# A change to a kernel

A Trainium2 kernel in raw Bass. Each change is traced through the code before it is run; then its result is given, and at the end why.

## The inputs

The reference program's inputs, by name, type and shape:

~~~text
x: float32 [16, 128, 128]
cond_1024: float32 [16, 128]
ctx_768: float32 [16, 128, 96]
L0_xcond_ln1_w: float32 [128]
L0_xcond_ln1_b: float32 [128]
L0_xcond_g1_w: float32 [128, 128]
L0_xcond_g1_b: float32 [128]
L0_xcond_b1_w: float32 [128, 128]
L0_xcond_b1_b: float32 [128]
L0_xcond_ln2_w: float32 [128]
L0_xcond_ln2_b: float32 [128]
L0_xcond_g2_w: float32 [128, 128]
L0_xcond_g2_b: float32 [128]
L0_xcond_b2_w: float32 [128, 128]
L0_xcond_b2_b: float32 [128]
L0_xcond_sa_wq: float32 [128, 1024]
L0_xcond_sa_wkv: float32 [128, 2048]
L0_xcond_sa_wo: float32 [1024, 128]
L0_xcond_sa_bo: float32 [128]
L0_xcond_ca_lnc_w: float32 [96]
L0_xcond_ca_lnc_b: float32 [96]
L0_xcond_ca_wq: float32 [128, 1024]
L0_xcond_ca_wkv: float32 [96, 2048]
L0_xcond_ca_wo: float32 [1024, 128]
L0_xcond_ca_bo: float32 [128]
L0_xcond_ff_w1: float32 [128, 512]
L0_xcond_ff_b1: float32 [512]
L0_xcond_ff_w2: float32 [512, 128]
L0_xcond_ff_b2: float32 [128]
L1_xcond_W_ada: float32 [128, 768]
L1_xcond_b_ada: float32 [768]
L1_xcond_W_qkv: float32 [128, 384]
L1_xcond_b_qkv: float32 [384]
L1_xcond_W_proj: float32 [128, 128]
L1_xcond_b_proj: float32 [128]
L1_xcond_W_ctx: float32 [96, 128]
L1_xcond_b_ctx: float32 [128]
L1_xcond_W_q: float32 [128, 128]
L1_xcond_W_k: float32 [128, 128]
L1_xcond_W_v: float32 [128, 128]
L1_xcond_W_out: float32 [128, 128]
L1_xcond_b_out: float32 [128]
L1_xcond_W_fc1: float32 [128, 512]
L1_xcond_b_fc1: float32 [512]
L1_xcond_W_fc2: float32 [512, 128]
L1_xcond_b_fc2: float32 [128]
L2_xcond_n1_w: float32 [128, 256]
L2_xcond_n1_b: float32 [256]
L2_xcond_n2_w: float32 [128, 256]
L2_xcond_n2_b: float32 [256]
L2_xcond_n3_w: float32 [128, 256]
L2_xcond_n3_b: float32 [256]
L2_xcond_q1: float32 [128, 1024]
L2_xcond_k1: float32 [128, 1024]
L2_xcond_v1: float32 [128, 1024]
L2_xcond_o1_w: float32 [1024, 128]
L2_xcond_o1_b: float32 [128]
L2_xcond_q2: float32 [128, 1024]
L2_xcond_k2: float32 [96, 1024]
L2_xcond_v2: float32 [96, 1024]
L2_xcond_o2_w: float32 [1024, 128]
L2_xcond_o2_b: float32 [128]
L2_xcond_ff_w1: float32 [128, 1024]
L2_xcond_ff_b1: float32 [1024]
L2_xcond_ff_w2: float32 [512, 128]
L2_xcond_ff_b2: float32 [128]
L3_xcond_adaln_w: float32 [1152, 128]
L3_xcond_adaln_b: float32 [1152]
L3_xcond_qn_w: float32 [8]
L3_xcond_qn_b: float32 [8]
L3_xcond_kn_w: float32 [8]
L3_xcond_kn_b: float32 [8]
L3_xcond_ca_in_w: float32 [384, 128]
L3_xcond_ca_in_b: float32 [384]
L3_xcond_ca_out_w: float32 [128, 128]
L3_xcond_ca_out_b: float32 [128]
L3_xcond_cond_w: float32 [128, 96]
L3_xcond_cond_b: float32 [128]
L3_xcond_w1: float32 [512, 128]
L3_xcond_w3: float32 [512, 128]
L3_xcond_w2: float32 [128, 512]
~~~

## The kernel

This version passes the check below. Parts that the changes do not touch are left out, as marked.

~~~python
import concourse.bass as bass
from concourse import mybir
from contextlib import ExitStack
import numpy as np
S, N, D, CD = 16, 128, 128, 96
H, DH, HD = 16, 64, 8
MID = H * DH
BANKS, BANK = 8, 512
T4 = 4
STREAMS = 4
KIND = ["rope", "rope", "ff", "small", "small", "ff", "flat", "flat", "ff", "small", "small", "ff"]
CROSS = [False, True, False] * 4
LAST = len(KIND) - 1
EPS = [1e-5] * 3 + [1e-6] * 3 + [1e-5] * 3 + [1e-6] * 3
EPS_CTX = 1e-5
EPS_HEAD = 1e-6
MODPAIR = [0, 0, 1, 2, 3, 4, 5, 6, 7, 8, 9, 10]
NMOD = 11
L2_FF, L3_SELF, L3_CROSS, L3_FF = 8, 9, 10, 11
VEC = {n: i for i, n in enumerate(
    ["ln1_w", "ln1_b", "ln2_w", "ln2_b"]
    + [f"raw{i}" for i in range(22)]
    + [f"ff1_0_{t}" for t in range(4)] + ["bq1", "bk1", "bctx", "bv1"] + [f"fc1_{t}" for t in range(4)]
    + [f"ff1_2_{t}" for t in range(8)] + ["qn_w", "qn_b", "kn_w", "kn_b", "bq3", "bk3", "bcond", "bv3"])}
ROW = {n: i for i, n in enumerate(
    ["o0", "o1", "o2", "o3", "o4", "o5", "o6", "o7", "o8", "o10", "g0", "g1", "g2"])}
OUT_ROW = ["o0", "o1", "o2", "o3", "o4", "o5", "o6", "o7", "o8", None, "o10", None]
CONST, _c = {}, 0
for _n, _w in [("ident", 128), ("center", 128), ("mean8", H), ("spread", 128), ("gather", 128), ("rowmask", 4),
               ("colmask", 512), ("cosq", 64), ("sinq", 64), ("cosk", 64), ("sink", 64), ("neghalf", 1)]:
    CONST[_n] = slice(_c, _c + _w)
    _c += _w
NCONST = _c
PE, DVE, ACTE, POOL = "TensorE", "VectorE", "ScalarE", "GpSimd"
REACH = {PE: 0.25, DVE: 0.13, ACTE: 0.2, POOL: 0.1}
TABLE_LOAD = 1.3
REFILL = 0.1
AGE = 30.0
SPARE = 2
OWN = ("PV", "PJ", "D", "O0", "O1")
def vec(n):
    return n / 960 + 0.065
def steps_of(b, s):
    k = KIND[b]
    out = []
    def add(engine, step, cost, *after, fills=(), empties=None):
        out.append(((engine, step, b, s), cost, [a if len(a) == 4 else (*a, b, s) for a in after], fills, empties))
    before = [(DVE, "sum", b - 1, s)] if b else [(DVE, "sum", LAST, s - STREAMS)] if s >= STREAMS else []
# ... lines 49 to 62 left out
    if k in ("rope", "flat"):
# ... lines 64 to 68 left out
        for n in ("Q0", "K0", "Q1", "K1"):
            add(PE, n, 0.89, (DVE, "T"), *([source] if n[0] == "K" else []), fills=(n,))
            if k == "rope":
                turned = n[0] + "T" + n[1]
                add(DVE, n, 1.26, (PE, n), empties=n)
                add(POOL, "R" + n, 1.24, (DVE, n))
                add(PE, turned, 0.44, (POOL, "R" + n), fills=(turned,))
                add(ACTE, turned, 0.48, (PE, turned), empties=turned)
            else:
                add(DVE, n, vec(512), (PE, n), empties=n)
        for i in range(2):
            add(PE, f"V{i}", 0.87, source, (DVE, "T"), fills=(f"V{i}",))
            add(ACTE, f"V{i}", 0.48, (PE, f"V{i}"), empties=f"V{i}")
        for i in range(2):
            q = [(ACTE, f"{n}T{i}") if k == "rope" else (DVE, f"{n}{i}") for n in "QK"]
            add(PE, f"S{2 * i}", 1.09, *q, fills=(f"S{2 * i}", f"S{2 * i + 1}"))
    elif k == "small":
        if b == L3_SELF:
            add(PE, "HC", 0.22, (DVE, "T"), fills=("HC",))
# ... lines 88 to 131 left out
        add(DVE, "sum", 0.22 if b < L3_SELF else 0.5, (PE, "D"), total, empties="D")
        return out
    for g in range(4):
        add(DVE, f"max{g}", vec(512), (PE, "S0" if k == "small" else f"S{g // 2 * 2}"))
        add(ACTE, f"exp{g}", 1.38, (DVE, f"max{g}"), empties=f"S{g}")
        add(DVE, f"rcp{g}", 0.08, (ACTE, f"exp{g}"))
        add(POOL, f"prob{g}", 1.0, (DVE, f"rcp{g}"))
# ... lines 139 to 148 left out
        return out
    for i in range(2):
        turned = [(turns_on(b, g), f"PT{g}") for g in (2 * i, 2 * i + 1)]
        add(PE, f"O{i}", 1.1, *turned, (ACTE, f"V{i}"), fills=(f"O{i}",))
        add(ACTE, f"O{i}", 0.48, (PE, f"O{i}"), empties=f"O{i}")
        add(PE, f"PJ{i}", 0.9, (ACTE, f"O{i}"), *([(PE, "PJ0")] if i else []), fills=() if i else ("PJ",))
    add(DVE, "sum", 0.22, (PE, "PJ1"), total, empties="PJ")
    return out
def turns_on(b, g):
    return ACTE if KIND[b] == "rope" and g % 2 else DVE
def table_of(key):
    engine, step, b, _ = key
    if engine != ACTE or not (step[0] == "U" or step[:3] == "exp"):
        return None
    return {2: "gelu", 5: "gelu_tanh", 8: "gelu"}.get(b, "exp")
def schedule():
    cost, after, fills, empties, users, way = {}, {}, {}, {}, {}, {}
# ... lines 166 to 172 left out
    stack = list(after)
# ... lines 174 to 187 left out
    end, bank_of, table = {}, {}, "exp"
# ... lines 189 to 209 left out
        _, key, start, banks = best
        e, _, b, s = key
        switch = table_of(key) not in (None, table)
        table = table_of(key) or table
# ... lines 214 to 218 left out
        for unit, i in zip(fills[key], banks):
# ... lines 220 to 229 left out
ORDER, BANK_OF, FILLS, MODELLED = schedule()
UNIT, _turns = {}, [0] * BANKS
# ... lines 232 to 234 left out
        UNIT[_key[2], _key[3], _n] = (_bank, _turns[_bank])
        _turns[_bank] += 1
SETUP = [1] + [0] * (BANKS - 1)
SIGNAL_OF = {
# ... lines 239 to 241 left out
def signal_of(engine, step, b):
    if (engine, step) in SIGNAL_OF:
        return SIGNAL_OF[engine, step]
    if engine == DVE and step[:3] in ("max", "rcp"):
        return step[:3]
    if engine == POOL:
        return "prob" if step[0] == "p" else "rotated"
    if engine == DVE and step == "sum" and L3_SELF <= b < LAST:
        return "sum"
    if engine == ACTE and step == "U0" and b == L3_FF:
        return "tanh"
    return None
AT, _total = {}, {}
for _engine in ORDER:
    for _, _step, _b, _s in ORDER[_engine]:
# ... lines 257 to 260 left out
ROPED = [_key for _key in ORDER[DVE] if KIND[_key[2]] == "rope" and _key[1] in ("Q0", "Q1", "K0", "K1")]
ROPE_GROUP = {"Q0": 0, "K0": 1, "Q1": 2, "K1": 3}
WEIGHTS = ["wq0", "wk0", "wv0", "wo0", "cq0", "ck0", "cv0", "co0", "f10", "f20",
# ... lines 264 to 266 left out
FIRST_USE = {"w": 0, "c": 1, "f": 2}
def part_of(name):
    layer = int(name[-1])
    return FIRST_USE[name[0]] if layer == 0 else 2 + layer
PARTS = 6
PART_COUNT = [sum(part_of(n) == i for n in WEIGHTS) for i in range(PARTS)]
PART_OF_BLOCK = {0: 0, 1: 1, 2: 2, 3: 3, 6: 4, 9: 5}
def tile_of(g, j):
    return DH * (g % 2), T4 * (g // 2) + j
def build(nc, x, ctx, ctx_t, cond_t, vecs, lnc, rows, consts, setup_w, w, out):
    fp32 = mybir.dt.float32
    ALU = mybir.AluOpType
    ACT = mybir.ActivationFunctionType
    AX = mybir.AxisListType.X
    stack = ExitStack()
    with stack:
        def sb(name, *shape):
            return stack.enter_context(nc.sbuf_tensor(name, list(shape), fp32))
        def sem(name):
            return stack.enter_context(nc.semaphore(name))
        W = {n: sb("w_" + n, *a.shape) for n, a in w.items()}
        C = sb("consts", 128, NCONST)
        V = sb("vecs", 128, len(VEC))
        LNC = sb("lnc", CD, 2)
        R = sb("rows", 128, len(ROW) * D)
# ... lines 292 to 297 left out
        prod = sb("prod", 128, 2, BANK)
        def each(name, *shape):
            return [sb(f"{name}{p}", *shape) for p in range(STREAMS)]
        ctxT = each("ctxT", CD, N)
        X = each("X", N, D)
# ... lines 303 to 305 left out
        hT = each("hT", D, N)
        kvT = each("kvT", D, N)
# ... lines 308 to 314 left out
        qT = each("qT", 128, H // 2, N)
        kT = each("kT", 128, H // 2, N)
        VV = each("VV", N, MID)
        E = each("E", N, H, N)
        flat = lambda t: t.rearrange("p a b -> p (a b)")
# ... lines 320 to 335 left out
        ps = stack.enter_context(nc.psum_tensor("ps", [128, BANKS, BANK], fp32))
        bank_full = [sem(f"bank_full{b}") for b in range(BANKS)]
        bank_drained = [sem(f"bank_drained{b}") for b in range(BANKS)]
# ... lines 339 to 343 left out
        ctxT_loaded = [sem(f"ctxT_loaded{p}") for p in range(STREAMS)]
# ... lines 345 to 351 left out
        signal = {n: sem(n + "_ready") for n in sorted(_total)}
        def bank(u, a=0, b=BANK):
            return ps[:, u[0], a:b]
        def c(name):
            return C[:, CONST[name]]
        def v(name):
            return V[:, VEC[name]:VEC[name] + 1]
        def row(name, n=1):
            return R[:, ROW[name] * D:(ROW[name] + n) * D]
        def filled(u):
            return SETUP[u[0]] + u[1] + 1
        def emptied(u):
            return SETUP[u[0]] + u[1] + 1
        def vacant(u):
            return SETUP[u[0]] + u[1]
        def sum_unit(b, s):
            return UNIT[b, s, "D" if KIND[b] == "ff" else "PJ"]
        waited = {}
        def fresh(eng, semaphore, count):
            covered = waited.get((eng, semaphore.name), 0) >= count
            if not covered:
                waited[eng, semaphore.name] = count
            return not covered
        block = stack.enter_context(nc.Block())
        @block.sync
        def _(sp):
            def load(s):
                p = s % STREAMS
                sp.dma_start(xin[p], x[s]).then_inc(x_loaded[p], 16)
                sp.dma_start(cin[p], ctx[s]).then_inc(x_loaded[p], 16)
                sp.dma_start(ctxT[p][:, :], ctx_t[s]).then_inc(ctxT_loaded[p], 16)
            sp.dma_start(condT[:, :], cond_t).then_inc(cond_loaded, 16)
            sp.dma_start(V[:, :], vecs).then_inc(cond_loaded, 16)
            sp.dma_start(stage["mod_lin"], setup_w["mod_lin"]).then_inc(mod_loaded, 16)
            sp.dma_start(stage["mod_silu"], setup_w["mod_silu"]).then_inc(mod_loaded, 16)
            sp.dma_start(C[:, :], consts).then_inc(small_loaded, 16)
            sp.dma_start(LNC[:, :], lnc).then_inc(small_loaded, 16)
            for s in range(STREAMS):
                load(s)
            sp.dma_start(R[:, :], rows.partition_broadcast(128)).then_inc(small_loaded, 16)
            for n in WEIGHTS:
                sp.dma_start(W[n][:], w[n]).then_inc(part_loaded[part_of(n)], 16)
            for _, step, b, s in ORDER[DVE]:
                if step == "sum" and b == L3_CROSS and s + STREAMS < S:
                    count = AT["sum", "sum", b, s]
                    if fresh(sp, signal["sum"], count):
                        sp.wait_ge(signal["sum"], count)
                    load(s + STREAMS)
                elif step == "sum" and b == LAST:
                    p = s % STREAMS
                    sp.wait_ge(out_ready[p], s // STREAMS + 1)
                    sp.dma_start(out[s], X[p][:, :]).then_inc(out_done[p], 16)
            for p in range(STREAMS):
                sp.wait_ge(out_done[p], 16 * len(range(p, S, STREAMS)))
        @block.tensor
        def _(pe):
# ... lines 408 to 421 left out
            def step_of(step, b, s):
# ... lines 423 to 432 left out
                if step == "T":
                    count = AT["norm", "norm", b, s]
                    if fresh(pe, signal["norm"], count):
                        pe.wait_ge(signal["norm"], count)
                    nc.tensor.transpose(bank(u, 0, N), xn[p][:, :], c("ident")).then_inc(bank_full[u[0]], 1)
                    if b in PART_OF_BLOCK:
                        part = PART_OF_BLOCK[b]
                        if fresh(pe, part_loaded[part], 16 * PART_COUNT[part]):
                            pe.wait_ge(part_loaded[part], 16 * PART_COUNT[part])
                elif step == "CT":
                    nc.tensor.transpose(ps[0:CD, u[0], 0:N], cn[p][:, :], c("ident")).then_inc(bank_full[u[0]], 1)
                elif step == "C":
                    unit = UNIT[b - 1, s, "T"]
                    if fresh(pe, bank_drained[unit[0]], emptied(unit)):
                        pe.wait_ge(bank_drained[unit[0]], emptied(unit))
                    if fresh(pe, ctxT_loaded[p], 16 * (s // STREAMS + 1)):
                        pe.wait_ge(ctxT_loaded[p], 16 * (s // STREAMS + 1))
                    mm(bank(u, 0, N), W["ctx1" if b == 4 else "cond3"][:, :], ctxT[p][:, :],
                       start=True, stop=True).then_inc(bank_full[u[0]], 1)
                elif step == "G":
                    mm(bank(u, 0, 3 * D), siluT[:, s:s + 1].broadcast_to([128, N]), W["gate3"][:, :],
                       start=True, stop=True).then_inc(bank_full[u[0]], 1)
                elif step in ("Q0", "Q1", "K0", "K1"):
                    i = int(step[1])
                    unit = UNIT[b, s, "T"]
                    if fresh(pe, bank_drained[unit[0]], emptied(unit)):
                        pe.wait_ge(bank_drained[unit[0]], emptied(unit))
                    of_context = step[0] == "K" and CROSS[b]
                    wt = W[f"{wide}{step[0].lower()}{layer}"]
                    if k == "rope":
                        if of_context:
                            unit = UNIT[b, s, "CT"]
                            if fresh(pe, bank_drained[unit[0]], emptied(unit)):
                                pe.wait_ge(bank_drained[unit[0]], emptied(unit))
                        mm(bank(u), kvT[p][0:CD, :] if of_context else hT[p][:, :], wt[:, i * BANK:(i + 1) * BANK],
                           start=True, stop=True).then_inc(bank_full[u[0]], 1)
                    else:
                        if of_context:
                            if fresh(pe, ctxT_loaded[p], 16 * (s // STREAMS + 1)):
                                pe.wait_ge(ctxT_loaded[p], 16 * (s // STREAMS + 1))
                        for j in range(T4):
                            t = T4 * i + j
                            last = mm(bank(u, j * N, (j + 1) * N), wt[:, t * 128:(t + 1) * 128],
                                      ctxT[p][:, :] if of_context else hT[p][:, :], start=True, stop=True)
                        last.then_inc(bank_full[u[0]], 1)
                elif step in ("V0", "V1"):
                    i = int(step[1])
                    unit = UNIT[b, s, "T"]
# ... lines 481 to 488 left out
                    elif b == 7:
                        if fresh(pe, ctxT_loaded[p], 16 * (s // STREAMS + 1)):
                            pe.wait_ge(ctxT_loaded[p], 16 * (s // STREAMS + 1))
                        src = ctxT[p][:, :]
                    mm(bank(u), src, W[f"{wide}v{layer}"][:, i * BANK:(i + 1) * BANK],
                       start=True, stop=True).then_inc(bank_full[u[0]], 1)
                elif step in ("U0", "U1"):
                    unit = UNIT[b, s, "T"]
# ... lines 497 to 508 left out
                elif step == "VAR":
                    count = AT["squares", "squares", b, s]
                    if fresh(pe, signal["squares"], count):
                        pe.wait_ge(signal["squares"], count)
                    mm(bank(u, 0, H), hsq[p], c("mean8"), start=True, stop=True).then_inc(bank_full[u[0]], 1)
                elif step == "RS":
                    count = AT["factors", "factors", b, s]
                    if fresh(pe, signal["factors"], count):
                        pe.wait_ge(signal["factors"], count)
                    mm(bank(u, 0, N), hsq[p], c("ident"), start=True, stop=True).then_inc(bank_full[u[0]], 1)
                elif step in ("Q", "K", "V"):
                    unit = UNIT[b, s, "T"]
# ... lines 521 to 528 left out
                    if b == L3_SELF:
                        mm(bank(u, 0, D), hT[p][:, :], c("spread"), start=True, stop=True).then_inc(bank_full[u[0]], 1)
                    else:
                        wt = W[{3: "qkv1", 4: "cqkv1", 10: "cqkv3"}[b]]
# ... lines 533 to 536 left out
                            i = "QK".index(step)
                            mm(bank(u, 0, N), wt[:, i * D:(i + 1) * D], src[:, :], start=True, stop=True)\
                                .then_inc(bank_full[u[0]], 1)
                elif step[:2] in ("QT", "KT"):
                    n = step[0] + step[2]
                    count = AT["rotated", "R" + n, b, s]
                    if fresh(pe, signal["rotated"], count):
                        pe.wait_ge(signal["rotated"], count)
                    for j in range(T4):
                        last = nc.tensor.transpose(bank(u, j * N, (j + 1) * N), E[p][:, T4 * ROPE_GROUP[n] + j, :], c("ident"))
                    last.then_inc(bank_full[u[0]], 1)
                elif step[0] == "S" and k == "small":
                    if b == L3_SELF:
                        count = AT["keys", "keys", b, s]
# ... lines 551 to 560 left out
                        q0 = 32 * r
                        mm(bank(unit), qT[p][q0:q0 + 32, 0, :], kT[p][q0:q0 + 32, 0:T4, :], start=True, stop=True)\
                            .then_inc(bank_full[unit[0]], 1)
                elif step[0] == "S":
                    g = int(step[1])
                    turned = "T" if k == "rope" else ""
                    for n in "QK":
                        unit = UNIT[b, s, f"{n}{turned}{g // 2}"]
                        if fresh(pe, bank_drained[unit[0]], emptied(unit)):
                            pe.wait_ge(bank_drained[unit[0]], emptied(unit))
                    for j in range(T4):
                        for i, unit in enumerate(units):
                            p0, t = tile_of(g + i, j)
                            last = mm(bank(unit, j * N, (j + 1) * N), qT[p][p0:p0 + DH, t, :],
                                      kT[p][p0:p0 + DH, t, :], start=True, stop=True)
                            if j == T4 - 1:
# ... lines 577 to 583 left out
                        last = nc.tensor.transpose(bank(u, j * N, (j + 1) * N), E[p][:, T4 * g + j, :], c("ident"))
# ... lines 585 to 599 left out
                        last.then_inc(bank_full[u[0]], 1)
                elif step in ("O0", "O1"):
                    i = int(step[1])
                    unit = UNIT[b, s, f"V{i}"]
                    if fresh(pe, bank_drained[unit[0]], emptied(unit)):
                        pe.wait_ge(bank_drained[unit[0]], emptied(unit))
                    for g in (2 * i, 2 * i + 1):
                        unit = UNIT[b, s, f"PT{g}"]
                        if fresh(pe, bank_drained[unit[0]], emptied(unit)):
                            pe.wait_ge(bank_drained[unit[0]], emptied(unit))
                    for j in range(T4):
                        for g in (2 * i, 2 * i + 1):
                            p0, t = tile_of(g, j)
                            last = mm(ps[p0:p0 + DH, u[0], j * N:(j + 1) * N], VV[p][:, t * 128 + p0:t * 128 + p0 + DH],
                                      E[p][:, T4 * g + j, :], start=True, stop=True, tile_position=(0, p0))
                    last.then_inc(bank_full[u[0]], 1)
                elif step in ("PJ0", "PJ1"):
                    i = int(step[2])
                    unit = UNIT[b, s, f"O{i}"]
                    if fresh(pe, bank_drained[unit[0]], emptied(unit)):
                        pe.wait_ge(bank_drained[unit[0]], emptied(unit))
                    u = UNIT[b, s, "PJ"]
                    for t in range(T4 * i, T4 * i + T4):
                        last = mm(bank(u, 0, D), qT[p][:, t, :], W[f"{wide}o{layer}"][:, t, :], start=(t == 0), stop=(t == 7))
                    if i:
                        last.then_inc(bank_full[u[0]], 1)
                elif step == "D":
# ... lines 627 to 632 left out
                elif step == "PJ":
# ... lines 634 to 637 left out
                    mm(bank(u, 0, D), hT[p][:, :], wp[:, :] if wp is not None else c("gather"),
                       start=True, stop=True).then_inc(bank_full[u[0]], 1)
            set_up()
            for _, step, b, s in ORDER[PE]:
                step_of(step, b, s)
        @block.scalar
        def _(act):
            def step_of(step, b, s):
                p = s % STREAMS
                if step[:3] == "exp":
                    g = int(step[3])
                    u = UNIT[b, s, f"S{g}"]
                    count = AT["max", f"max{g}", b, s]
                    if fresh(act, signal["max"], count):
                        act.wait_ge(signal["max"], count)
                    for j in range(T4):
                        h = T4 * g + j
                        last = nc.scalar.activation(E[p][:, h, :], bank(u, j * N, (j + 1) * N), ACT.Exp,
                                                    bias=negmax[p][:, h:h + 1], accum_out=sums[p][:, h:h + 1])
                    last.then_inc(bank_drained[u[0]], 1)
                    return
                u = UNIT[b, s, step]
                if fresh(act, bank_full[u[0]], filled(u)):
                    act.wait_ge(bank_full[u[0]], filled(u))
                if step in ("V0", "V1"):
                    i = int(step[1])
                    nc.scalar.activation(VV[p][:, i * BANK:(i + 1) * BANK], bank(u), ACT.Copy)\
                        .then_inc(bank_drained[u[0]], 1)
                elif step in ("O0", "O1"):
                    i = int(step[1])
                    nc.scalar.activation(qT[p][:, T4 * i:T4 * i + T4, :], bank(u).rearrange("p (t n) -> p t n", t=T4),
                                         ACT.Copy).then_inc(bank_drained[u[0]], 1)
                elif step[:2] in ("QT", "KT"):
                    i = int(step[2])
                    dst = (qT if step[0] == "Q" else kT)[p]
                    nc.scalar.activation(dst[:, T4 * i:T4 * i + T4, :], bank(u).rearrange("p (t n) -> p t n", t=T4),
                                         ACT.Copy).then_inc(bank_drained[u[0]], 1)
                elif step[:2] == "PT":
                    g = int(step[2])
                    nc.scalar.activation(E[p][:, T4 * g:T4 * g + T4, :], bank(u).rearrange("p (t n) -> p t n", t=T4),
                                         ACT.Copy).then_inc(bank_drained[u[0]], 1)
                elif step == "Q":
                    nc.scalar.activation(qT[p][:, 0, :], bank(u, 0, N), ACT.Identity,
                                         bias=qbias[b][:, :] if b in qbias else 0.0, scale=float(HD) ** -0.5)\
                        .then_inc(bank_drained[u[0]], 1)
                elif b < L2_FF:
                    f, name = (ACT.Gelu, "ff1_0_") if b == 2 else (ACT.Gelu_apprx_tanh, "fc1_")
                    for t in range(T4):
                        last = nc.scalar.activation(hid[p][:, t, :], bank(u, t * N, (t + 1) * N), f, bias=v(f"{name}{t}"))
                    last.then_inc(bank_drained[u[0]], 1)
                elif b == L2_FF:
                    for t in range(T4):
                        last = nc.scalar.activation(act_out[p][:, t, :], bank(u, t * N, (t + 1) * N), ACT.Gelu,
                                                    bias=v(f"ff1_2_{T4 + t}"))
                    last.then_inc(bank_drained[u[0]], 1)
                else:
                    nc.scalar.activation(act_out[p], bank(u).rearrange("p (t n) -> p t n", t=T4), ACT.Tanh,
                                         scale=0.5).then_inc(signal["tanh"], 1)
            act.wait_ge(cond_loaded, 32)
            nc.scalar.activation(silu_t[:, 0:S], condT[:, :], ACT.Tanh, scale=0.5).then_inc(silu_in, 1)
            act.wait_ge(q_constants, 1)
            for _, step, b, s in ORDER[ACTE]:
                step_of(step, b, s)
# ... lines 701 to 703 left out
            def step_of(step, b, s):
                p = s % STREAMS
                if step == "power":
                    count = AT["moments", "aggr", b, s]
                    if fresh(pool, signal["moments"], count):
                        pool.wait_ge(signal["moments"], count)
                    n = 1 if b else 2
                    tt(rstd[p][:, 0:n], ve[p][:, 0:n], c("neghalf").broadcast_to([128, n]), ALU.pow)\
                        .then_inc(signal["power"], 1)
                elif step == "gb":
                    unit = UNIT[L3_SELF, s, "G"]
                    if fresh(pool, bank_drained[unit[0]], emptied(unit)):
                        pool.wait_ge(bank_drained[unit[0]], emptied(unit))
                    tt(gb[p], gates[p][:, D:2 * D], row("o10"), ALU.mult).then_inc(signal["gb"], 1)
                elif step == "xb":
                    src = X[p][:, :]
                    if b == 0:
                        count = AT["stats", "stats", b, s]
                        if fresh(pool, signal["stats"], count):
                            pool.wait_ge(signal["stats"], count)
                        src = xin[p]
                    else:
                        if b - 1 < L3_SELF:
                            unit = sum_unit(b - 1, s)
                            if fresh(pool, bank_drained[unit[0]], emptied(unit)):
                                pool.wait_ge(bank_drained[unit[0]], emptied(unit))
                        else:
                            count = AT["sum", "sum", b - 1, s]
                            if fresh(pool, signal["sum"], count):
                                pool.wait_ge(signal["sum"], count)
                    if b == L3_CROSS:
                        count = AT["gb", "gb", b, s]
                        if fresh(pool, signal["gb"], count):
                            pool.wait_ge(signal["gb"], count)
                    tt(xb[p][:, :], src, gb[p] if b == L3_CROSS else row(OUT_ROW[b]), ALU.add).then_inc(signal["xb"], 1)
                elif step == "inverse":
                    unit = UNIT[b, s, "VAR"]
                    if fresh(pool, bank_drained[unit[0]], emptied(unit)):
                        pool.wait_ge(bank_drained[unit[0]], emptied(unit))
                    tt(hrs[p], hve[p], c("neghalf").broadcast_to([128, H]), ALU.pow).then_inc(signal["inverse"], 1)
                elif step[0] == "R":
                    n = step[1:]
                    unit = UNIT[b, s, n]
                    if fresh(pool, bank_drained[unit[0]], emptied(unit)):
                        pool.wait_ge(bank_drained[unit[0]], emptied(unit))
                    m = ROPED.index((DVE, n, b, s))
                    g = ROPE_GROUP[n]
                    rot = flat(E[p][:, T4 * g:T4 * g + T4, :])
                    tt(rot, rot, prod[:, m % 2, :], ALU.add).then_inc(signal["rotated"], 1)
                else:
                    g = int(step[4])
                    count = AT["rcp", f"rcp{g}", b, s]
                    if fresh(pool, signal["rcp"], count):
                        pool.wait_ge(signal["rcp"], count)
                    e = E[p][:, T4 * g:T4 * g + T4, :]
                    tt(e, e, rinv[p][:, T4 * g:T4 * g + T4].unsqueeze(2).broadcast_to([N, T4, N]),
                       ALU.mult).then_inc(signal["prob"], 1)
# ... lines 761 to 764 left out
        def _(dve):
# ... lines 766 to 768 left out
                def link(ins):
                    ins.then_inc(setup_step, 1)
                    n[0] += 1
                    dve.wait_ge(setup_step, n[0])
# ... lines 773 to 822 left out
            def step_of(step, b, s):
# ... lines 824 to 903 left out
                elif step == "T":
# ... lines 905 to 912 left out
                    ts(hT[p][:, :], bank(u, 0, N), mod[:, s, m:m + 1], mod[:, s, m + 1:m + 2],
                       ALU.mult, ALU.add).then_inc(bank_drained[u[0]], 1)
                elif step == "CT":
                    u = UNIT[b, s, "CT"]
                    if fresh(dve, bank_full[u[0]], filled(u)):
                        dve.wait_ge(bank_full[u[0]], filled(u))
                    ts(kvT[p][0:CD, :], ps[0:CD, u[0], 0:N], LNC[:, 0:1], LNC[:, 1:2],
                       ALU.mult, ALU.add).then_inc(bank_drained[u[0]], 1)
                elif step == "C":
                    u = UNIT[b, s, "C"]
# ... lines 923 to 926 left out
                elif step == "G":
                    u = UNIT[b, s, "G"]
                    if fresh(dve, bank_full[u[0]], filled(u)):
                        dve.wait_ge(bank_full[u[0]], filled(u))
                    tt(gates[p], bank(u, 0, 3 * D), row("g0", 3), ALU.add).then_inc(bank_drained[u[0]], 1)
                elif step in ("Q0", "Q1", "K0", "K1") and k == "rope":
                    m = ROPED.index((DVE, step, b, s))
                    if m >= 2:
                        _, old, old_b, old_s = ROPED[m - 2]
                        count = AT["rotated", "R" + old, old_b, old_s]
                        if fresh(dve, signal["rotated"], count):
                            dve.wait_ge(signal["rotated"], count)
                    u = UNIT[b, s, step]
                    if fresh(dve, bank_full[u[0]], filled(u)):
                        dve.wait_ge(bank_full[u[0]], filled(u))
                    q = bank(u).rearrange("p (h i e) -> p h i e", h=8, e=2)
                    cos, sin = (c("cosq"), c("sinq")) if step[0] == "Q" else (c("cosk"), c("sink"))
                    g = ROPE_GROUP[step]
                    a = flat(E[p][:, T4 * g:T4 * g + T4, :]).rearrange("p (h i) -> p h i", h=8)
                    sw = prod[:, m % 2, :].rearrange("p (h i e) -> p h i e", h=8, e=2)
                    sn = sin.rearrange("p (i e) -> p i e", e=2)
                    tt(a, bank(u).rearrange("p (h i) -> p h i", h=8), cos.unsqueeze(1).broadcast_to([128, 8, DH]), ALU.mult)
                    tt(sw[:, :, :, 0], q[:, :, :, 1], sn[:, :, 0].unsqueeze(1).broadcast_to([128, 8, 32]), ALU.mult)
                    tt(sw[:, :, :, 1], q[:, :, :, 0], sn[:, :, 1].unsqueeze(1).broadcast_to([128, 8, 32]), ALU.mult)\
                        .then_inc(bank_drained[u[0]], 1)
                elif step in ("Q0", "Q1", "K0", "K1"):
                    i = int(step[1])
# ... lines 954 to 960 left out
                    else:
                        nc.vector.tensor_copy(kT[p][:, T4 * i:T4 * i + T4, :], src).then_inc(bank_drained[u[0]], 1)
                elif step == "K":
                    u = UNIT[b, s, "K"]
# ... lines 965 to 968 left out
                    if b == 4:
                        tt(kT[p][:, 0:T4, :], keys, own, ALU.mult).then_inc(bank_drained[u[0]], 1)
                    else:
                        stt(out=kT[p][:, 0:T4, :], in0=keys, scalar=v("bk1" if b == 3 else "bk3"), in1=own,
                            op0=ALU.add, op1=ALU.mult).then_inc(bank_drained[u[0]], 1)
                elif step == "V":
                    u = UNIT[b, s, "V"]
                    if fresh(dve, bank_full[u[0]], filled(u)):
                        dve.wait_ge(bank_full[u[0]], filled(u))
                    tt(vmask[p], bank(u, 0, D).unsqueeze(1).broadcast_to([N, T4, D]),
                       c("colmask").rearrange("p (r f) -> p r f", r=T4), ALU.mult).then_inc(bank_drained[u[0]], 1)
                elif step == "HC":
                    u = UNIT[b, s, "HC"]
# ... lines 982 to 1022 left out
                else:
# ... lines 1024 to 1027 left out
                    if fresh(dve, bank_drained[unit[0]], emptied(unit)):
                        dve.wait_ge(bank_drained[unit[0]], emptied(unit))
                    tt(flat(hid[p]), flat(mid[p]), bank(u), ALU.mult).then_inc(bank_drained[u[0]], 1)
            set_up()
            aggregated = [7]
            for _, step, b, s in ORDER[DVE]:
                step_of(step, b, s)
def constants():
# ... lines 1036 to 1045 left out
    t[:, CONST["colmask"]] = member.T.reshape(1, -1)
    inv = (1.0 / np.float32(10000.0) ** (np.arange(0, DH, 2, dtype=np.float32) / np.float32(DH))).astype(np.float32)
    ang = np.arange(N, dtype=np.float32)[:, None] * inv[None, :]
    cos = np.repeat(np.cos(ang), 2, axis=1)
    sin = np.stack([-np.sin(ang), np.sin(ang)], axis=-1).reshape(N, DH)
    scale = float(DH) ** -0.5
    t[:, CONST["cosk"]], t[:, CONST["sink"]] = cos, sin
    t[:, CONST["cosq"]], t[:, CONST["sinq"]] = cos * scale, sin * scale
    t[:, CONST["neghalf"]] = -0.5
    return t
OUT_FEATURE = np.arange(128).reshape(T4, T4, HD).transpose(1, 0, 2).reshape(128)
def laid_out(a):
    L0, L1, L2, L3 = ({k.removeprefix(f"L{i}_xcond_"): v for k, v in a.items() if k.startswith(f"L{i}_")}
                      for i in range(4))
    down = lambda m: m.reshape(T4, 128, D).transpose(1, 0, 2)
    over = lambda m: m.reshape(8, 128, D).transpose(1, 0, 2)
    f = OUT_FEATURE
    ada_w, ada_b = L3["adaln_w"].reshape(9, D, D), L3["adaln_b"].reshape(9, D)
    plain, gate = [0, 1, 3, 4, 6, 7], [2, 5, 8]
    t16 = lambda v: np.tile(v, H)
    vecs = [L0["ln1_w"], L0["ln1_b"], L0["ln2_w"], L0["ln2_b"], L0["g1_b"], L0["b1_b"], L0["g2_b"], L0["b2_b"]]
    vecs += list(L1["b_ada"].reshape(6, D))
    for n in ("n1_b", "n2_b", "n3_b"):
        vecs += list(L2[n].reshape(2, D))
    vecs += [ada_b[i] for i in plain] + list(L0["ff_b1"].reshape(4, D))
    vecs += [L1["b_qkv"][0:D], L1["b_qkv"][D:2 * D], L1["b_ctx"], L1["b_qkv"][2 * D:][f]] + list(L1["b_fc1"].reshape(4, D))
    vecs += list(L2["ff_b1"].reshape(8, D))
    vecs += [t16(L3["qn_w"]), t16(L3["qn_b"]), t16(L3["kn_w"]), t16(L3["kn_b"])]
    vecs += [L3["ca_in_b"][0:D], L3["ca_in_b"][D:2 * D], L3["cond_b"], L3["ca_in_b"][2 * D:][f]]
    rows = [L0["sa_bo"], L0["ca_bo"], L0["ff_b2"], L1["b_proj"], L1["b_out"], L1["b_fc2"],
            L2["o1_b"], L2["o2_b"], L2["ff_b2"], L3["ca_out_b"]]
    rows += [ada_b[i] for i in gate]
    wide = lambda q, k, v: np.concatenate([q, k, v[:, f]], axis=1)
    in3 = L3["ca_in_w"].T
    w = {"wq0": L0["sa_wq"], "wk0": L0["sa_wkv"][:, :MID], "wv0": L0["sa_wkv"][:, MID:], "wo0": over(L0["sa_wo"]),
         "cq0": L0["ca_wq"], "ck0": L0["ca_wkv"][:, :MID], "cv0": L0["ca_wkv"][:, MID:], "co0": over(L0["ca_wo"]),
         "f10": L0["ff_w1"], "f20": down(L0["ff_w2"]),
         "qkv1": wide(L1["W_qkv"][:, :D], L1["W_qkv"][:, D:2 * D], L1["W_qkv"][:, 2 * D:]),
         "proj1": L1["W_proj"][f], "ctx1": L1["W_ctx"],
         "cqkv1": wide(L1["W_q"], L1["W_k"], L1["W_v"]), "out1": L1["W_out"][f],
         "f11": L1["W_fc1"], "f21": down(L1["W_fc2"]),
         "wq2": L2["q1"], "wk2": L2["k1"], "wv2": L2["v1"], "wo2": over(L2["o1_w"]),
         "cq2": L2["q2"], "ck2": L2["k2"], "cv2": L2["v2"], "co2": over(L2["o2_w"]),
         "f12": L2["ff_w1"], "f22": down(L2["ff_w2"]),
         "gate3": np.concatenate([ada_w[i].T for i in gate], axis=1), "cond3": L3["cond_w"].T,
         "cqkv3": wide(in3[:, :D], in3[:, D:2 * D], in3[:, 2 * D:]), "out3": L3["ca_out_w"].T[f],
         "f13": np.concatenate([L3["w1"].T, L3["w3"].T], axis=1), "f23": down(L3["w2"].T)}
    setup_w = {"mod_lin": np.concatenate([L0["g1_w"], L0["b1_w"], L0["g2_w"], L0["b2_w"],
                                          L2["n1_w"], L2["n2_w"], L2["n3_w"]], axis=1),
               "mod_silu": np.concatenate([L1["W_ada"]] + [ada_w[i].T for i in plain], axis=1)}
    main = {"x": a["x"], "ctx": a["ctx_768"], "ctx_t": a["ctx_768"].transpose(0, 2, 1), "cond_t": a["cond_1024"].T,
            "vecs": np.stack(vecs, axis=1), "lnc": np.stack([L0["ca_lnc_w"], L0["ca_lnc_b"]], axis=1),
            "rows": np.concatenate(rows), "consts": constants()}
    return main, setup_w, w
def kernel(**inputs):
# ... lines 1101 to 1105 left out
    def declare(group, prefix):
        aps = {}
        for name, a in group.items():
            a = np.ascontiguousarray(a)
            arrays[prefix + name] = a
            aps[name] = nc.dram_tensor(prefix + name, a.shape, mybir.dt.from_np(a.dtype), kind="ExternalInput").ap()
        return aps
    m, s, r = declare(main, "in_"), declare(setup_w, "set_"), declare({n: w[n] for n in WEIGHTS}, "res_")
    out = nc.dram_tensor("out_x", (S, N, D), mybir.dt.float32, kind="ExternalOutput").ap()
# ... lines 1115 to 1117 left out
~~~

## The check

Each version is built for the chip and then run in the instruction-level simulator with its race detector on. The run must end, and the outputs must be finite and agree with the reference within bounds. A version can fail by a data race, a semaphore race, a deadlock, NaN or inf, wrong values, a read of memory that it has not written, or a refusal by the build. The simulator fills memory that was never written with NaN and refuses most reads of bytes that still belong to an earlier tile.

## Change 1, to the kernel above

~~~diff
--- before.py
+++ after.py
@@ -27,7 +27,7 @@
 OUT_ROW = ["o0", "o1", "o2", "o3", "o4", "o5", "o6", "o7", "o8", None, "o10", None]
 CONST, _c = {}, 0
 for _n, _w in [("ident", 128), ("center", 128), ("mean8", H), ("spread", 128), ("gather", 128), ("rowmask", 4),
-               ("colmask", 512), ("cosq", 64), ("sinq", 64), ("cosk", 64), ("sink", 64), ("neghalf", 1)]:
+               ("colmask", 512), ("cos", 128), ("sin", 128), ("negsin", 128), ("neghalf", 1)]:
     CONST[_n] = slice(_c, _c + _w)
     _c += _w
 NCONST = _c
@@ -69,19 +69,17 @@
         for n in ("Q0", "K0", "Q1", "K1"):
             add(PE, n, 0.89, (DVE, "T"), *([source] if n[0] == "K" else []), fills=(n,))
             if k == "rope":
-                turned = n[0] + "T" + n[1]
                 add(DVE, n, 1.26, (PE, n), empties=n)
                 add(POOL, "R" + n, 1.24, (DVE, n))
-                add(PE, turned, 0.44, (POOL, "R" + n), fills=(turned,))
-                add(ACTE, turned, 0.48, (PE, turned), empties=turned)
             else:
                 add(DVE, n, vec(512), (PE, n), empties=n)
         for i in range(2):
             add(PE, f"V{i}", 0.87, source, (DVE, "T"), fills=(f"V{i}",))
             add(ACTE, f"V{i}", 0.48, (PE, f"V{i}"), empties=f"V{i}")
-        for i in range(2):
-            q = [(ACTE, f"{n}T{i}") if k == "rope" else (DVE, f"{n}{i}") for n in "QK"]
-            add(PE, f"S{2 * i}", 1.09, *q, fills=(f"S{2 * i}", f"S{2 * i + 1}"))
+        if k == "rope":
+            add(PE, "S0", 2.1, *[(POOL, "R" + n) for n in ("Q0", "K0", "Q1", "K1")], fills=("S0", "S1", "S2", "S3"))
+        for i in range(2 if k == "flat" else 0):
+            add(PE, f"S{2 * i}", 1.09, (DVE, f"Q{i}"), (DVE, f"K{i}"), fills=(f"S{2 * i}", f"S{2 * i + 1}"))
     elif k == "small":
         if b == L3_SELF:
             add(PE, "HC", 0.22, (DVE, "T"), fills=("HC",))
@@ -132,7 +130,7 @@
         add(DVE, "sum", 0.22 if b < L3_SELF else 0.5, (PE, "D"), total, empties="D")
         return out
     for g in range(4):
-        add(DVE, f"max{g}", vec(512), (PE, "S0" if k == "small" else f"S{g // 2 * 2}"))
+        add(DVE, f"max{g}", vec(512), (PE, "S0" if k != "flat" else f"S{g // 2 * 2}"))
         add(ACTE, f"exp{g}", 1.38, (DVE, f"max{g}"), empties=f"S{g}")
         add(DVE, f"rcp{g}", 0.08, (ACTE, f"exp{g}"))
         add(POOL, f"prob{g}", 1.0, (DVE, f"rcp{g}"))
@@ -149,7 +147,8 @@
         return out
     for i in range(2):
         turned = [(turns_on(b, g), f"PT{g}") for g in (2 * i, 2 * i + 1)]
-        add(PE, f"O{i}", 1.1, *turned, (ACTE, f"V{i}"), fills=(f"O{i}",))
+        values = [(ACTE, f"V{n}") for n in ((0, 1) if k == "rope" else (i,))]
+        add(PE, f"O{i}", 1.1, *turned, *values, fills=(f"O{i}",))
         add(ACTE, f"O{i}", 0.48, (PE, f"O{i}"), empties=f"O{i}")
         add(PE, f"PJ{i}", 0.9, (ACTE, f"O{i}"), *([(PE, "PJ0")] if i else []), fills=() if i else ("PJ",))
     add(DVE, "sum", 0.22, (PE, "PJ1"), total, empties="PJ")
@@ -271,8 +270,8 @@
 PARTS = 6
 PART_COUNT = [sum(part_of(n) == i for n in WEIGHTS) for i in range(PARTS)]
 PART_OF_BLOCK = {0: 0, 1: 1, 2: 2, 3: 3, 6: 4, 9: 5}
-def tile_of(g, j):
-    return DH * (g % 2), T4 * (g // 2) + j
+def tile_of(b, g, j):
+    return DH * (g % 2), 2 * j + g // 2 if KIND[b] == "rope" else T4 * (g // 2) + j
 def build(nc, x, ctx, ctx_t, cond_t, vecs, lnc, rows, consts, setup_w, w, out):
     fp32 = mybir.dt.float32
     ALU = mybir.AluOpType
@@ -459,22 +458,20 @@
                         pe.wait_ge(bank_drained[unit[0]], emptied(unit))
                     of_context = step[0] == "K" and CROSS[b]
                     wt = W[f"{wide}{step[0].lower()}{layer}"]
-                    if k == "rope":
-                        if of_context:
-                            unit = UNIT[b, s, "CT"]
-                            if fresh(pe, bank_drained[unit[0]], emptied(unit)):
-                                pe.wait_ge(bank_drained[unit[0]], emptied(unit))
-                        mm(bank(u), kvT[p][0:CD, :] if of_context else hT[p][:, :], wt[:, i * BANK:(i + 1) * BANK],
-                           start=True, stop=True).then_inc(bank_full[u[0]], 1)
-                    else:
-                        if of_context:
-                            if fresh(pe, ctxT_loaded[p], 16 * (s // STREAMS + 1)):
-                                pe.wait_ge(ctxT_loaded[p], 16 * (s // STREAMS + 1))
-                        for j in range(T4):
-                            t = T4 * i + j
-                            last = mm(bank(u, j * N, (j + 1) * N), wt[:, t * 128:(t + 1) * 128],
-                                      ctxT[p][:, :] if of_context else hT[p][:, :], start=True, stop=True)
-                        last.then_inc(bank_full[u[0]], 1)
+                    src = hT[p][:, :]
+                    if of_context and k == "rope":
+                        unit = UNIT[b, s, "CT"]
+                        if fresh(pe, bank_drained[unit[0]], emptied(unit)):
+                            pe.wait_ge(bank_drained[unit[0]], emptied(unit))
+                        src = kvT[p][0:CD, :]
+                    elif of_context:
+                        if fresh(pe, ctxT_loaded[p], 16 * (s // STREAMS + 1)):
+                            pe.wait_ge(ctxT_loaded[p], 16 * (s // STREAMS + 1))
+                        src = ctxT[p][:, :]
+                    for j in range(T4):
+                        t = T4 * i + j
+                        last = mm(bank(u, j * N, (j + 1) * N), wt[:, t * 128:(t + 1) * 128], src, start=True, stop=True)
+                    last.then_inc(bank_full[u[0]], 1)
                 elif step in ("V0", "V1"):
                     i = int(step[1])
                     unit = UNIT[b, s, "T"]
@@ -537,14 +534,6 @@
                             i = "QK".index(step)
                             mm(bank(u, 0, N), wt[:, i * D:(i + 1) * D], src[:, :], start=True, stop=True)\
                                 .then_inc(bank_full[u[0]], 1)
-                elif step[:2] in ("QT", "KT"):
-                    n = step[0] + step[2]
-                    count = AT["rotated", "R" + n, b, s]
-                    if fresh(pe, signal["rotated"], count):
-                        pe.wait_ge(signal["rotated"], count)
-                    for j in range(T4):
-                        last = nc.tensor.transpose(bank(u, j * N, (j + 1) * N), E[p][:, T4 * ROPE_GROUP[n] + j, :], c("ident"))
-                    last.then_inc(bank_full[u[0]], 1)
                 elif step[0] == "S" and k == "small":
                     if b == L3_SELF:
                         count = AT["keys", "keys", b, s]
@@ -561,16 +550,29 @@
                         q0 = 32 * r
                         mm(bank(unit), qT[p][q0:q0 + 32, 0, :], kT[p][q0:q0 + 32, 0:T4, :], start=True, stop=True)\
                             .then_inc(bank_full[unit[0]], 1)
+                elif step[0] == "S" and k == "rope":
+                    for n in ("Q0", "K0", "Q1", "K1"):
+                        count = AT["rotated", "R" + n, b, s]
+                        if fresh(pe, signal["rotated"], count):
+                            pe.wait_ge(signal["rotated"], count)
+                    for j in range(T4):
+                        q, k0 = (T4 * ROPE_GROUP[f"{n}{j // 2}"] + 2 * (j % 2) for n in "QK")
+                        for e in range(2):
+                            for r, unit in enumerate(units):
+                                rows = slice(32 * r, 32 * r + 32)
+                                last = mm(bank(unit, j * N, (j + 1) * N), E[p][rows, q + e, :], E[p][rows, k0 + e, :],
+                                          start=(e == 0), stop=(e == 1))
+                                if j == T4 - 1 and e == 1:
+                                    last.then_inc(bank_full[unit[0]], 1)
                 elif step[0] == "S":
                     g = int(step[1])
-                    turned = "T" if k == "rope" else ""
                     for n in "QK":
-                        unit = UNIT[b, s, f"{n}{turned}{g // 2}"]
+                        unit = UNIT[b, s, f"{n}{g // 2}"]
                         if fresh(pe, bank_drained[unit[0]], emptied(unit)):
                             pe.wait_ge(bank_drained[unit[0]], emptied(unit))
                     for j in range(T4):
                         for i, unit in enumerate(units):
-                            p0, t = tile_of(g + i, j)
+                            p0, t = tile_of(b, g + i, j)
                             last = mm(bank(unit, j * N, (j + 1) * N), qT[p][p0:p0 + DH, t, :],
                                       kT[p][p0:p0 + DH, t, :], start=True, stop=True)
                             if j == T4 - 1:
@@ -600,16 +602,17 @@
                         last.then_inc(bank_full[u[0]], 1)
                 elif step in ("O0", "O1"):
                     i = int(step[1])
-                    unit = UNIT[b, s, f"V{i}"]
-                    if fresh(pe, bank_drained[unit[0]], emptied(unit)):
-                        pe.wait_ge(bank_drained[unit[0]], emptied(unit))
+                    for n in ((0, 1) if k == "rope" else (i,)):
+                        unit = UNIT[b, s, f"V{n}"]
+                        if fresh(pe, bank_drained[unit[0]], emptied(unit)):
+                            pe.wait_ge(bank_drained[unit[0]], emptied(unit))
                     for g in (2 * i, 2 * i + 1):
                         unit = UNIT[b, s, f"PT{g}"]
                         if fresh(pe, bank_drained[unit[0]], emptied(unit)):
                             pe.wait_ge(bank_drained[unit[0]], emptied(unit))
                     for j in range(T4):
                         for g in (2 * i, 2 * i + 1):
-                            p0, t = tile_of(g, j)
+                            p0, t = tile_of(b, g, j)
                             last = mm(ps[p0:p0 + DH, u[0], j * N:(j + 1) * N], VV[p][:, t * 128 + p0:t * 128 + p0 + DH],
                                       E[p][:, T4 * g + j, :], start=True, stop=True, tile_position=(0, p0))
                     last.then_inc(bank_full[u[0]], 1)
@@ -619,8 +622,10 @@
                     if fresh(pe, bank_drained[unit[0]], emptied(unit)):
                         pe.wait_ge(bank_drained[unit[0]], emptied(unit))
                     u = UNIT[b, s, "PJ"]
-                    for t in range(T4 * i, T4 * i + T4):
-                        last = mm(bank(u, 0, D), qT[p][:, t, :], W[f"{wide}o{layer}"][:, t, :], start=(t == 0), stop=(t == 7))
+                    for j in range(T4):
+                        _, t = tile_of(b, 2 * i, j)
+                        last = mm(bank(u, 0, D), qT[p][:, T4 * i + j, :], W[f"{wide}o{layer}"][:, t, :],
+                                  start=(i == 0 and j == 0), stop=(i == 1 and j == T4 - 1))
                     if i:
                         last.then_inc(bank_full[u[0]], 1)
                 elif step == "D":
@@ -666,11 +671,6 @@
                 elif step in ("O0", "O1"):
                     i = int(step[1])
                     nc.scalar.activation(qT[p][:, T4 * i:T4 * i + T4, :], bank(u).rearrange("p (t n) -> p t n", t=T4),
-                                         ACT.Copy).then_inc(bank_drained[u[0]], 1)
-                elif step[:2] in ("QT", "KT"):
-                    i = int(step[2])
-                    dst = (qT if step[0] == "Q" else kT)[p]
-                    nc.scalar.activation(dst[:, T4 * i:T4 * i + T4, :], bank(u).rearrange("p (t n) -> p t n", t=T4),
                                          ACT.Copy).then_inc(bank_drained[u[0]], 1)
                 elif step[:2] == "PT":
                     g = int(step[2])
@@ -939,15 +939,13 @@
                     u = UNIT[b, s, step]
                     if fresh(dve, bank_full[u[0]], filled(u)):
                         dve.wait_ge(bank_full[u[0]], filled(u))
-                    q = bank(u).rearrange("p (h i e) -> p h i e", h=8, e=2)
-                    cos, sin = (c("cosq"), c("sinq")) if step[0] == "Q" else (c("cosk"), c("sink"))
+                    x_ = bank(u).rearrange("p (t e n) -> p t e n", t=2, e=2)
                     g = ROPE_GROUP[step]
-                    a = flat(E[p][:, T4 * g:T4 * g + T4, :]).rearrange("p (h i) -> p h i", h=8)
-                    sw = prod[:, m % 2, :].rearrange("p (h i e) -> p h i e", h=8, e=2)
-                    sn = sin.rearrange("p (i e) -> p i e", e=2)
-                    tt(a, bank(u).rearrange("p (h i) -> p h i", h=8), cos.unsqueeze(1).broadcast_to([128, 8, DH]), ALU.mult)
-                    tt(sw[:, :, :, 0], q[:, :, :, 1], sn[:, :, 0].unsqueeze(1).broadcast_to([128, 8, 32]), ALU.mult)
-                    tt(sw[:, :, :, 1], q[:, :, :, 0], sn[:, :, 1].unsqueeze(1).broadcast_to([128, 8, 32]), ALU.mult)\
+                    sw = prod[:, m % 2, :].rearrange("p (t e n) -> p t e n", t=2, e=2)
+                    tt(E[p][:, T4 * g:T4 * g + T4, :], bank(u).rearrange("p (t n) -> p t n", t=T4),
+                       c("cos").unsqueeze(1).broadcast_to([128, T4, N]), ALU.mult)
+                    tt(sw[:, :, 0, :], x_[:, :, 1, :], c("negsin").unsqueeze(1).broadcast_to([128, 2, N]), ALU.mult)
+                    tt(sw[:, :, 1, :], x_[:, :, 0, :], c("sin").unsqueeze(1).broadcast_to([128, 2, N]), ALU.mult)\
                         .then_inc(bank_drained[u[0]], 1)
                 elif step in ("Q0", "Q1", "K0", "K1"):
                     i = int(step[1])
@@ -1046,13 +1044,12 @@
     t[:, CONST["colmask"]] = member.T.reshape(1, -1)
     inv = (1.0 / np.float32(10000.0) ** (np.arange(0, DH, 2, dtype=np.float32) / np.float32(DH))).astype(np.float32)
     ang = np.arange(N, dtype=np.float32)[:, None] * inv[None, :]
-    cos = np.repeat(np.cos(ang), 2, axis=1)
-    sin = np.stack([-np.sin(ang), np.sin(ang)], axis=-1).reshape(N, DH)
-    scale = float(DH) ** -0.5
-    t[:, CONST["cosk"]], t[:, CONST["sink"]] = cos, sin
-    t[:, CONST["cosq"]], t[:, CONST["sinq"]] = cos * scale, sin * scale
+    root = float(DH) ** -0.25
+    for name, table in (("cos", np.cos(ang)), ("sin", np.sin(ang)), ("negsin", -np.sin(ang))):
+        t[:, CONST[name]] = np.tile(table.T, (T4, 1)) * root
     t[:, CONST["neghalf"]] = -0.5
     return t
+TURNED = np.arange(MID).reshape(T4, T4, DH // 2, 2).transpose(0, 3, 1, 2).reshape(MID)
 OUT_FEATURE = np.arange(128).reshape(T4, T4, HD).transpose(1, 0, 2).reshape(128)
 def laid_out(a):
     L0, L1, L2, L3 = ({k.removeprefix(f"L{i}_xcond_"): v for k, v in a.items() if k.startswith(f"L{i}_")}
@@ -1077,8 +1074,8 @@
     rows += [ada_b[i] for i in gate]
     wide = lambda q, k, v: np.concatenate([q, k, v[:, f]], axis=1)
     in3 = L3["ca_in_w"].T
-    w = {"wq0": L0["sa_wq"], "wk0": L0["sa_wkv"][:, :MID], "wv0": L0["sa_wkv"][:, MID:], "wo0": over(L0["sa_wo"]),
-         "cq0": L0["ca_wq"], "ck0": L0["ca_wkv"][:, :MID], "cv0": L0["ca_wkv"][:, MID:], "co0": over(L0["ca_wo"]),
+    w = {"wq0": L0["sa_wq"][:, TURNED], "wk0": L0["sa_wkv"][:, :MID][:, TURNED], "wv0": L0["sa_wkv"][:, MID:], "wo0": over(L0["sa_wo"]),
+         "cq0": L0["ca_wq"][:, TURNED], "ck0": L0["ca_wkv"][:, :MID][:, TURNED], "cv0": L0["ca_wkv"][:, MID:], "co0": over(L0["ca_wo"]),
          "f10": L0["ff_w1"], "f20": down(L0["ff_w2"]),
          "qkv1": wide(L1["W_qkv"][:, :D], L1["W_qkv"][:, D:2 * D], L1["W_qkv"][:, 2 * D:]),
          "proj1": L1["W_proj"][f], "ctx1": L1["W_ctx"],
~~~

### Trace

1. Hunks in order.
 - Constants: `cosq/sinq/cosk/sink` (256 columns) become `cos/sin/negsin` (384). `consts` grows by 128 columns, 512 B per partition.
 - `steps_of`: QT/KT steps go. A single rope `S0` fills S0 to S3. Rope `max{g}` hangs on `S0`. Rope `O{i}` waits for V0 and V1.
 - `tile_of` takes `b`, and rope heads get a new order.
 - PE Q/K: rope uses four matmuls with the weight stationary, as flat does.
 - PE: QT/KT transposes removed. A new rope score step reads `E` directly and accumulates over `e` into four banks.
 - PE `O`, `PJ`: new V waits and new t indices.
 - ACT: the QT/KT copies into `qT`/`kT` are removed.
 - DVE rope: the rotation runs on the transposed layout. Host: `TURNED` weight columns and new tables.

2. Layout of Q and K. `TURNED` reshapes 1024 to (4, 4, 32, 2) and transposes with (0, 3, 1, 2). Column a·256 + e·128 + r·32 + i therefore holds feature a·256 + r·64 + 2i + e, which is head 4a+r, pair i, half e. A stationary slice t = 2a+e gives partition 32r+i. Step Q0 makes t = 0..3 (a = 0, 1) and Q1 makes t = 4..7. The DVE view `"p (t e n) -> p t e n", t=2, e=2` matches this. Shapes: `wt` is 128 (or 96 for cross K) by 128 and `src` is [128 or 96, 128], so each matmul fills 128 columns of the bank and four fill it.

3. Rotation values. `np.tile(table.T, (T4, 1))` is 128 by N, with row 32r+i holding angle i, as required. Half 0 receives x0·cos + x1·negsin, half 1 receives x1·cos + x0·sin. That is the old formula. Both sides carry DH^-0.25, whose product is the old DH^-0.5. Closed by `* root`.

4. Scores. For j = 0: q = 0, k0 = 4. For j = 1: 2 and 6. For j = 2: 8 and 12. For j = 3: 10 and 14. Rows 32r to 32r+31 hold head 4j+r, and the e = 0 and e = 1 products sum to the 64-deep dot product. Bank r sees j0e0, j0e1, j1e0 and so on. Does a later `start` destroy a partial sum? The Trainium skill's PSUM page says the first-matmul flag clears written bits across the bank but not data. Each j pair is finished before the next starts in that bank, so this closes. Row tile r always writes bank `units[r]`, so different row tiles do not share a bank.

5. Head order afterwards. Bank S{g}, column j, is head 4j+g, so `E` index 4g+j holds it. `tile_of` gives p0 = 64(g%2), t = 2j+g//2; t·128+p0 = 64(4j+g), the correct V columns. For g = 3, j = 3: t = 7, p0 = 64, head 15. O{i} column j holds t = 2j+i in `qT[p][:, T4*i+j]`, and PJ uses `tile_of(b, 2*i, j)` = 2j+i. Flat gives 4i+j as before. Since t now spans both V halves, O0 needs V0 and V1, and the loop `for n in ((0, 1) if k == "rope" ...` waits for both.

6. Waits that left with QT/KT. The score step formerly waited for the drains of QT/KT. It now waits on `signal["rotated"]` for all four of RQ0, RK0, RQ1, RK1, whose Pool adds are the last writers of the Q/K bytes in `E`. The read after write is covered.

7. The other side: who overwrites those bytes in `E`? Formerly scores read `qT`/`kT`, and exp wrote `E` freely. Now exp writes `E[p][:, T4*g+j, :]` over all 128 partitions while scores read the same buffer. Are all score reads ordered before each exp?
 - exp0 writes indices 0..3. Those are read at j = 0, 1, well before bank S0's increment at j = 3, e = 1. Matmuls complete in program order by the skill's tensor page, so that increment covers them.
 - exp1 writes 4..7, the K0 group, also read only at j = 0, 1. Covered.
 - exp2 writes 8..11. At j = 3, e = 1 the order is r = 0, 1, 2, 3, each reading index q+e = 11 and k0+e = 15. Bank S2's increment comes on r = 2. The next matmul, r = 3, reads `E[p][96:128, 11, :]` and increments only bank S3.
 - exp3 writes 12..15 after S3, whose increment is the last. Covered.

8. What orders exp2 behind the r = 3 matmul? exp2 has one wait: `count = AT["max", f"max{g}", b, s]` with g = 2. It reads bank S2 by `u = UNIT[b, s, f"S{g}"]`. The DVE max body is left out, so its exact wait is not visible; the per-bank increments and `max{g}` naming fit a wait on its own bank's `bank_full`. With that, the chain is r = 2 matmul, max2, exp2; the r = 3 matmul hangs off none of it. max3 would order it, but exp2 does not wait for max3 when max2 is issued first.

9. Could an incidental edge cover it? An ACT wait on a later PE result of another stream between S0 and exp2 would, and so would such a DVE wait before max2. Sixteen samples and two rope blocks give 32 instances. Nothing printed forces such a wait in all of them, so the write of index 11, partitions 96 to 127, is left unordered with the read.

10. Remaining places. `qT` is written by O copies only, after the previous block's PJ reads via the sum and T chain. `rows` in the PE step is a local name; the sync engine's `rows` is untouched. `E[p][rows, ...]` starts at partitions 0, 32, 64, 96, like the small path's `qT` operands. PE bank vacancy waits and the bank allocator are left out; small blocks already take four score banks from one step. Growth is 512 B, and the total cannot be formed.

11. Forecast: arithmetic and layout close throughout. The exposed place is exp2 overwriting Q1's last tile in `E` while the fourth row tile's final score matmul may still read it. A data race is expected, with some doubt because the DVE max wait is not printed.

Verdict before the run: it fails with a data race (chance of passing: 27 in 100).

### Result

The version failed with a data race.

~~~text
RaceCondition: Single-core race (core 0)
WRITE(E0) without proper synchronization with prior op READ(E0) which is PE instruction #86, but this WRITE is only synchronized with PE instructions through #85.
Prior Instruction I-292 :  PE Matmult out=[dt.float32@ps_set+3968:[[4096, 128], [1, 128]]] in=[dt.float32@E0_set+198528:[[2048, 32], [1, 128]], dt.float32@E0_set+198016:[[2048, 32], [1, 128]]] start_tensor_calc=False stop_tensor_calc=True tile_size=(32, 128) tile_position=(96, 0)  update:S[bank_full7]++1
Current Instruction I-12130 : ACT Activation out=[dt.float32@E0_set+1408:[[2048, 128], [1, 128]], dt.float32@sums0_set+11:[[16, 128], [1, 1]]] in=[dt.float32@ps_set+3456:[[4096, 128], [1, 128]], dt.float32@negmax0_set+11:[[16, 128], [1, 1]], 1, 0] func=ActivationFunctionType.Exp  update:S[bank_drained6]++1
~~~

## Trying a fix

Step 7 found it: bank 6 and `sums0` column 11 mark exp2, writing index 11 (1408/128). PE #86 reads that index at partition 96 and signals only `bank_full7`, S3. A repair must make exp2 wait for S3; swapping the row tiles would expose index 15 to exp3.

~~~diff
--- before.py
+++ after.py
@@ -656,4 +656,8 @@
                     if fresh(act, signal["max"], count):
                         act.wait_ge(signal["max"], count)
+                    if KIND[b] == "rope" and g == 2:
+                        unit = UNIT[b, s, "S3"]
+                        if fresh(act, bank_full[unit[0]], filled(unit)):
+                            act.wait_ge(bank_full[unit[0]], filled(unit))
                     for j in range(T4):
                         h = T4 * g + j
~~~

The wait puts exp2 behind the last score matmul. Exp0 and exp1 overwrite tiles last read at j = 1, and exp3 follows S3. No new cycle arises, since the same `S0` step fills S3 without needing exp2; later `bank_full` increments come from TensorE and follow the counted one. No space is added. A fault hidden in the reworked rotation or scores remains possible, though their arithmetic closes, so a pass is likely. Chance of passing: 88 in 100.

The patched version passed the check.

The run confirms that exp2's wait for S3 removes the race; the patched version was not run on a chip. The patch cures the fault and keeps the change; exp2 can no longer overlap the last row tile's matmul. No printed place needs the same wait, provided that the left-out DVE max steps wait for their own banks; the try's "exp3 follows S3" rests on those lines too, and the pass supports it. "swapping the row tiles would expose index 15 to exp3" is a guess: exp3 would stay covered if issued after exp2, an order left out. The "must" in "A repair must make exp2 wait for S3" is therefore too strong: in that order the swap would be a repair as well.

## Why change 1 failed

The deciding rule, from the message: the write must be synchronized with the prior read. The Trainium skill's page "Trainium Architecture — The Big Picture" calls unsynchronized concurrent access to the same memory a real hazard. Before the change, scores read `qT`/`kT`. The last PE readers of the Q/K data in `E`, the QT/KT transposes, came before the scores through `bank_drained`.

On a chip the max and three activations lie between, so harm is possible but not shown (not run).

The trace in hindsight. Steps 7 and 8 decided it. One statement is false: step 10, "`qT` is written by O copies only"; ACT's `Q` step also writes `qT[p][:, 0, :]` in small blocks, so the words hold only within rope blocks. Step 8 rested on the left-out DVE max body, and step 9 on the absence of a printed incidental edge. The result settles both for the reported pair: the write is synchronized only through #85. No second fault showed. That the layout and rotation arithmetic is right is supported by the patched version's pass.

To carry over. When a change makes a multi-bank matmul step read a buffer that a later step overwrites, check that each overwriter is ordered after the last read of the bytes it overwrites, whichever bank that read's matmul fills; a wait for the bank it drains may not reach that read.
